# A change to a kernel

A Trainium2 kernel in raw Bass. Each change is traced through the code before it is run; then its result is given, and at the end why.

## The inputs

The reference program's inputs, by name, type and shape:

~~~text
x: float32 [16, 128, 128]
ctx_2048: float32 [16, 128, 256]
itok_Bx1_68_817: int32 [16, 1]
mask_BxS2_if0: int32 [16, 128]
mask_BxS2_fk1: float32 [16, 128]
g_xattn: float32 [4]
g_ffn: float32 [4]
L0_xattn_b: float32 [128]
L0_ffn_Wg: float32 [8, 128]
L0_ffn_bg: float32 [8]
L0_ffn_W1: float32 [8, 512, 128]
L0_ffn_b1: float32 [8, 512]
L0_ffn_W3: float32 [8, 512, 128]
L0_ffn_b3: float32 [8, 512]
L0_ffn_W2: float32 [8, 128, 512]
L0_ffn_b2: float32 [8, 128]
L1_xattn_W_in: float32 [128, 128]
L1_xattn_b_in: float32 [128]
L1_xattn_g_res: float32 [128]
L1_xattn_g_init: float32 [256]
L1_ffn_w1_w: float32 [512, 128]
L1_ffn_w1_s: float32 [512]
L1_ffn_w2_w: float32 [512, 128]
L1_ffn_w2_s: float32 [512]
L1_ffn_h1_w: float32 [512, 512]
L1_ffn_h1_s: float32 [512]
L1_ffn_h2_w: float32 [512, 512]
L1_ffn_h2_s: float32 [512]
L1_ffn_w3_w: float32 [128, 512]
L1_ffn_w3_s: float32 [128]
L2_xattn_W_src: float32 [256, 256]
L2_xattn_b_src: float32 [256]
L2_xattn_W_tgt: float32 [128, 128]
L2_xattn_b_tgt: float32 [128]
L2_xattn_W_out: float32 [128, 256]
L2_xattn_b_out: float32 [128]
L2_ffn_Wg: float32 [128, 8]
L2_ffn_bg: float32 [8]
L2_ffn_W1: float32 [8, 128, 512]
L2_ffn_b1: float32 [8, 512]
L2_ffn_W2: float32 [8, 512, 128]
L2_ffn_b2: float32 [8, 128]
L2_ffn_gamma: float32 [128]
L2_ffn_beta: float32 [128]
L3_xattn_w_qkv: float32 [384, 128]
L3_xattn_w_proj: float32 [128, 128]
L3_xattn_b_proj: float32 [128]
L3_ffn_router_w: float32 [128, 8]
L3_ffn_router_b: float32 [8]
L3_ffn_we_gate: float32 [8, 128, 128]
L3_ffn_we_up: float32 [8, 128, 128]
L3_ffn_we_down: float32 [8, 128, 128]
~~~

## The kernel

This version passes the check below. Parts that the changes do not touch are left out, as marked.

~~~python
from contextlib import ExitStack
import numpy as np
import concourse.bass as bass
from concourse import mybir
F32 = mybir.dt.float32
F32R = mybir.dt.float32r
I32 = mybir.dt.int32
U32 = mybir.dt.uint32
ALU = mybir.AluOpType
ACT = mybir.ActivationFunctionType
AX = mybir.AxisListType
NBAT = 16
# ... lines 13 to 37 left out
class Sig:
    def __init__(self, nc, ctx, name):
        self.sem = ctx.enter_context(nc.semaphore("s_" + name))
        self.base = 0
    def __call__(self, n):
        return self.sem, self.base + n
class Chain:
    def __init__(self, nc, ctx, name):
        self.sem = ctx.enter_context(nc.semaphore("s_" + name))
        self.n = 0
# ... lines 48 to 52 left out
class Names:
    OWN = [f"{n}{i}" for n in ("xg", "ga", "ys") for i in range(4)]
    def __init__(self, nc, ctx):
        self.nc, self.ctx = nc, ctx
        self.made, self.free = {}, []
# ... lines 58 to 69 left out
class Kernel:
    def __init__(self, nc, ctx, A, out):
        self.nc, self.ctx, self.A, self.out = nc, ctx, A, out
        self.sig = Names(nc, ctx)
        self.dv, self.po, self.ac = (Chain(nc, ctx, n) for n in ("dve_chain", "pool_chain", "act_chain"))
# ... lines 75 to 77 left out
        self.PS = [t[:, 512 * i:512 * i + 512] for t in (self.SA, self.SB) for i in range(2)] + \
                  [ctx.enter_context(nc.psum_tensor(f"bank{i}", [128, 512], F32)) for i in range(4, 8)]
        sb = self.sb
        self.X = sb(ctx, "X", [128, NBAT, 128])
        self.CTX = sb(ctx, "CTX", [128, NBAT, 256])
        self.DEP = sb(ctx, "DEP", [128, NBAT, 128])
# ... lines 84 to 95 left out
        self.ST = sb(ctx, "ST", [128, 9, 32])
# ... lines 97 to 103 left out
    def sb(self, stack, name, shape, dt=F32):
        return stack.enter_context(self.nc.sbuf_tensor(name, shape, dt))
# ... lines 106 to 133 left out
    def unused(self, bank, n):
        for _ in range(n):
            self.nc.tensor.transpose(self.PS[bank][:, 0:128], self.ident, self.ident)
# ... lines 137 to 150 left out
        nc, A, sig = self.nc, self.A, self.sig
        sp, act, dve, pool, pe = nc.sync, nc.scalar, nc.vector, nc.gpsimd, nc.tensor
        dv = self.dv
        self.SQ = SQ = self.sb(self.ctx, "SQ", [128, 4, NBAT])
        LI = self.sb(self.ctx, "LI", [128, NBAT], I32)
        CTX, X, BR, VC = self.CTX, self.X, self.BR, self.VC
# ... lines 157 to 159 left out
        act.dma_start(CTX[:, 0:4, :], A["ctx"][:, 0:4, :]).then_inc(sig("ctx0").sem, 16)
# ... lines 161 to 169 left out
        dve, st = self.nc.vector, self.ST[:, slot, :]
# ... lines 171 to 175 left out
        ins.then_inc(self.sig("stats").sem, 1)
    def pool_rsqrt(self, n, slot, k, rms=False, over=1.0):
        pool, rs = self.nc.gpsimd, self.RS[:, slot, :]
        mul, add = (1.0 + LN_EPS, LN_EPS * LN_EPS) if rms else (over, over * LN_EPS)
# ... lines 180 to 189 left out
    def pool_normal(self, n, slot, over, dst, src):
        pool, po, rs, mv = self.nc.gpsimd, self.po, self.RS[:, slot, :], self.ST[:, slot, 0:2]
        pool.wait_ge(*self.sig("stats")(n))
        pool.tensor_scalar(rs[:, 1:2], mv[:, 0:1], -1.0, 1.0, ALU.mult, ALU.mult).then_inc(*po.up())
        pool.tensor_scalar(rs[:, 0:1], mv[:, 1:2], over, over * LN_EPS, ALU.mult, ALU.add).then_inc(*po.up())
        pool.wait_ge(*po.now())
        pool.tensor_tensor(rs[:, 0:1], rs[:, 0:1], self.HALF[:, 0:1], ALU.pow).then_inc(*po.up())
        pool.wait_ge(*po.now())
        return pool.tensor_scalar(dst, src, rs[:, 1:2], rs[:, 0:1], ALU.add, ALU.mult)
class Heads:
    beside = False
    def __init__(self, K, st, tag, HD, NB, NV, extra=0):
        self.K, self.HD, self.NB, self.NV = K, HD, NB, NV
        self.step = 32 // HD
        self.NH = 128 // HD
        self.NG = self.NH // 4
        self.W = 128 * self.NG
        self.P = self.NH * NB // 8
        self.WO = 32 * self.NH
        sb = K.sb
        self.QT = sb(st, f"QT{tag}", [128, 4, self.W])
        self.NM = sb(st, f"NM{tag}", [128, 4, self.NH])
        self.NMT = sb(st, f"NMT{tag}", [self.NH, 2, 128])
        self.EE = sb(st, f"EE{tag}", [128, 2, 2 * self.P, 512])
        self.VV = sb(st, f"VV{tag}", [128, NV, self.WO])
        self.OT = sb(st, f"OT{tag}", [128, 2, self.WO + extra])
        self.ON = sb(st, f"ON{tag}", [128, 2, 160])
# ... lines 217 to 222 left out
        K = self.K
        eng.wait_ge(*K.sig("cp")(16))
        self.constant_rows(eng, self.QT[:, :, :].rearrange("p i w -> p (i w)"), 4 * self.NG, col).then_inc(K.sig("qc").sem, 1)
    def init_values(self):
        pool, K, HD, po = self.K.nc.gpsimd, self.K, self.HD, self.K.po
# ... lines 228 to 233 left out
        act, K, HD, n = self.K.nc.scalar, self.K, self.HD, self.NV * self.WO // 128
# ... lines 235 to 240 left out
    def counts(self):
        n, f = NBAT, NBAT * self.P
        return {"qc": 1, "sums_made": 1, "s1": f, "m1": f, "nm_turned": n, "nmt": n, "s2": f, "ee": f, "pv": n, "ot": n, "o_turned": n,
                "on": n, "part": self.parted} | {f"q{i}": 16 * 4 for i in range(4)} | {f"qm{i}": 16 * 4 for i in range(4)}
# ... lines 245 to 268 left out
        sp, sig = self.K.nc.sync, self.K.sig
# ... lines 270 to 286 left out
        pe, sig = self.K.nc.tensor, self.K.sig
# ... lines 288 to 290 left out
        pe, sig, K = self.K.nc.tensor, self.K.sig, self.K
# ... lines 292 to 336 left out
        pe, sig, NB = self.K.nc.tensor, self.K.sig, self.NB
# ... lines 338 to 347 left out
        pe, sig = self.K.nc.tensor, self.K.sig
# ... lines 349 to 351 left out
        act, sig = self.K.nc.scalar, self.K.sig
# ... lines 353 to 357 left out
        act, sig = self.K.nc.scalar, self.K.sig
# ... lines 359 to 364 left out
        act, sig = self.K.nc.scalar, self.K.sig
# ... lines 366 to 370 left out
        dve, sig, src = self.K.nc.vector, self.K.sig, self.K.SA[:, :]
# ... lines 372 to 383 left out
        dve.tensor_reduce(out, src, AX.X, ALU.max, negate=True).then_inc(sig("m1").sem, 1)
    def dve_out(self, b, T):
        dve, sig, dv, NH, HD = self.K.nc.vector, self.K.sig, self.K.dv, self.NH, self.HD
# ... lines 387 to 398 left out
        pe, sig = self.K.nc.tensor, self.K.sig
# ... lines 400 to 406 left out
        pe, sig = self.K.nc.tensor, self.K.sig
# ... lines 408 to 410 left out
class Heads3(Heads):
    beside = True
    def pe_keys_in(self, b):
        pe, sig = self.K.nc.tensor, self.K.sig
        pe.wait_ge(*sig(f"keys_in{b % 4}")(16 * (b // 4 + 1)))
        if b % 4 == 0:
            pe.wait_ge(*sig(f"context_in{b // 4}")(16))
class Attn0:
    LAST = NBAT + 3
    def __init__(self, K, st, early):
        self.K, self.early = K, early
        self.BMT = K.sb(st, "BMT0", [16, 2, 128])
        self.IT = K.sb(st, "IT0", [16, 1], I32)
        self.ITF = K.sb(st, "ITF0", [16, 1])
        self.B0 = K.sb(st, "B00", [16, 128])
        self.XN = K.sb(st, "XN0", [128, 2, 128])
        self.QC = K.sb(st, "QC0", [128, 2, 128])
        self.EQ, self.SC = (K.sb(st, n, [128, 512]) for n in ("EQ", "SC"))
        self.CB = self.UU = self.EQ
        self.MT = self.SC
        self.H = Heads0(K, st, "0", 8, 1, 4)
        self.KT = K.sb(st, "KT0", [128, 8, 512])
        self.keys_constant(K.nc.vector, 0)
    def keys_constant(self, eng, g):
        K = self.K
        if g < 2:
            eng.wait_ge(*K.sig("cp")(16))
        self.H.constant_rows(eng, self.KT[:, 4 * g:4 * g + 4, :].rearrange("p b k -> p (b k)"), 16, K.cp("kx")).then_inc(K.sig(f"kx{g}").sem, 1)
    def counts(self):
        n = NBAT
        return self.H.counts() | {"stats": n, "xn1": n, "x_turned": n, "qcc": n, "vv": n, "x_done": n,
                                  "key_masks": 16 * 16} | {f"kx{i}": 1 for i in range(2)} | \
            {"bm": 1, "itok": 16, "b0": 16} | {f"{n}{i}": 16 for n in ("x", "ctx") for i in range(1, 4)} | \
            {f"dep{n}": 4 for n in ("", "_eq", "_count", "_cb", "_sc", "_mix", "_mt", "_uu", "_sum", "_ms", "_rs")} | {f"keys_in{i}": 16 for i in range(4)}
# ... lines 445 to 447 left out
    def sp_keys(self, g):
        K, sig, sp = self.K, self.K.sig, self.K.nc.sync
# ... lines 450 to 454 left out
        sp.dma_start(self.KT[0:128:4, c:c + 4, :], K.A["keys"][:, 4 * g:4 * g + 4, :]).then_inc(sig(f"keys_in{g}").sem, 16)
    def sp_masks(self, b0, b1):
        K, sig, sp = self.K, self.K.sig, self.K.nc.sync
# ... lines 458 to 462 left out
        K, H, sig, sp = self.K, self.H, self.K.sig, self.K.nc.sync
# ... lines 464 to 468 left out
        X, CTX = K.X, K.CTX
# ... lines 470 to 489 left out
                sp.dma_start(CTX[:, 4 * g:4 * g + 4, :], K.A["ctx"][:, 4 * g:4 * g + 4, :]).then_inc(sig(f"ctx{g}").sem, 16)
# ... lines 491 to 499 left out
    def pe(self):
        K, H, sig, pe = self.K, self.H, self.K.sig, self.K.nc.tensor
        A, B, C = (K.PS[i][:, :] for i in (5, 6, 7))
        read_a, read_b, read_c = [], [], [sig("bidx")(1)]
        for s in range(0, self.LAST + 1):
# ... lines 505 to 508 left out
            if s < NBAT:
                for r in read_a:
                    pe.wait_ge(*r)
                pe.wait_ge(*sig("xn1")(s + 1))
                pe.transpose(A[:, 0:128], self.XN[:, s % 2, :], K.ident).then_inc(sig("x_turned").sem, 1)
# ... lines 514 to 519 left out
            if 0 <= b4 < NBAT:
                pe.wait_ge(*sig("vv")(b4 + 1))
# ... lines 522 to 551 left out
    def act(self):
        K, H, sig, act = self.K, self.H, self.K.sig, self.K.nc.scalar
        A, C = K.PS[5][:, :], K.PS[7][:, :]
        for s in range(0, self.LAST + 1):
# ... lines 556 to 558 left out
            if s < NBAT:
                act.wait_ge(*sig("x_turned")(s + 1))
# ... lines 561 to 580 left out
        K, sig, dve, dv = self.K, self.K.sig, self.K.nc.vector, self.K.dv
# ... lines 582 to 589 left out
    def dve(self):
        K, H, sig, dve, dv = self.K, self.H, self.K.sig, self.K.nc.vector, self.K.dv
        A, B, C = (K.PS[i][:, :] for i in (5, 6, 7))
        def stats(b):
# ... lines 594 to 632 left out
        K, sig, dve, dv, SQ = self.K, self.K.sig, self.K.nc.vector, self.K.dv, self.K.SQ
# ... lines 634 to 639 left out
    def pool_small(self, s):
        K, sig, pool, po = self.K, self.K.sig, self.K.nc.gpsimd, self.K.po
        if s == 0:
            self.keys_constant(pool, 1)
        if s == 6:
# ... lines 645 to 648 left out
            pool.tensor_scalar(K.br("bproj"), K.br("bproj"), K.TG[:, 3:4], 1.0, ALU.mult, ALU.mult).then_inc(*po.up())
            pool.wait_ge(*po.now())
        if s == 8:
# ... lines 652 to 654 left out
            pool.tensor_scalar(K.WS[:, g0:g1], K.WS[:, g0:g1], K.vc("gres"), 1.0, ALU.mult, ALU.mult).then_inc(*po.up())
            pool.wait_ge(*po.now())
            pool.tensor_scalar(K.WSh[:, :], K.WS[:, 0:WSH], 1.0, 1.0, ALU.mult, ALU.mult).then_inc(sig("ws_hi").sem, 1)
    def dve_depool_start(self, g):
        K, sig, dve, dv = self.K, self.K.sig, self.K.nc.vector, self.K.dv
        st, rs = K.ST[:, 4, :], K.RS[:, 4, :]
# ... lines 661 to 673 left out
        K, sig, dve, dv = self.K, self.K.sig, self.K.nc.vector, self.K.dv
        st, rs = K.ST[:, 4, :], K.RS[:, 4, :]
# ... lines 676 to 688 left out
        K, sig, dve = self.K, self.K.sig, self.K.nc.vector
# ... lines 690 to 697 left out
        K, sig, dve, dv = self.K, self.K.sig, self.K.nc.vector, self.K.dv
# ... lines 699 to 719 left out
    def pool_normal(self, b):
        K, sig, pool = self.K, self.K.sig, self.K.nc.gpsimd
        if b >= 2:
            pool.wait_ge(*sig("x_turned")(b - 1))
        src = K.X[:, b, :].rearrange("p (g u) -> p u g", g=4)
        dst = self.XN[:, b % 2, :].rearrange("p (u g) -> p u g", g=4)
        K.pool_normal(b + 1, b % 4, 8.0, dst, src).then_inc(sig("xn1").sem, 1)
    def pool(self):
        K, H, sig, pool = self.K, self.H, self.K.sig, self.K.nc.gpsimd
# ... lines 729 to 733 left out
        for s in range(0, self.LAST + 1):
# ... lines 735 to 737 left out
            if 0 <= bv < NBAT:
# ... lines 739 to 742 left out
                H.pool_values(bv % 4, K.CTX[:, bv, 128:256], 1.0).then_inc(sig("vv").sem, 1)
# ... lines 744 to 751 left out
class Features:
    def __init__(self, K, XB, banks):
        self.K, self.XB, self.banks = K, XB, banks
    def dve_normal(self, g, n, slot):
        K = self.K
# ... lines 757 to 760 left out
        K, pe = self.K, self.K.nc.tensor
# ... lines 762 to 764 left out
        K, act = self.K, self.K.nc.scalar
# ... lines 766 to 768 left out
        K, dve, c = self.K, self.K.nc.vector, slice(512 * g, 512 * g + 512)
        dve.wait_ge(*K.sig("xt_hi")(n))
        dve.tensor_tensor(K.XTl[:, c], T, K.XTh[:, c].bitcast(F32), ALU.subtract).then_inc(K.sig("xt_lo").sem, 1)
class Early:
    def __init__(self, K, st, tag, raw0, src, WN, parts, behind, bank):
        self.K, self.raw0, self.src, self.WN, self.parts = K, raw0, src, WN, parts
        self.WH = K.sb(st, f"WHE{tag}", [128, WN], F32R)
        self.WL = K.sb(st, f"WLE{tag}", [128, WN], F32R)
        self.XNB = K.sb(st, f"XNB{tag}", [128, 4, 512])
        self.T = K.PS[bank][:, :]
        self.stats_at = {4 * g + 3 + behind: g for g in range(3)}
        self.turn_at = {16: 0, 17: 1, 14 + behind: 2}
# ... lines 781 to 786 left out
        K, dve, dv, st = self.K, self.K.nc.vector, self.K.dv, self.K.ST[:, 5 + g, :]
# ... lines 788 to 793 left out
    def pool_rsqrt(self, g):
        K, pool, po = self.K, self.K.nc.gpsimd, self.K.po
        rs, mv = K.RS[:, 5 + g, :], K.ST[:, 5 + g, 0:8].rearrange("p (b c) -> p b c", c=2)
        pool.wait_ge(*K.sig("f_stats")(g + 1))
        pool.tensor_scalar(rs[:, 4:8], mv[:, :, 0], -1.0, 1.0, ALU.mult, ALU.mult).then_inc(*po.up())
        pool.tensor_scalar(rs[:, 0:4], mv[:, :, 1], 1.0, LN_EPS, ALU.mult, ALU.add).then_inc(*po.up())
        pool.wait_ge(*po.now())
        pool.tensor_tensor(rs[:, 0:4], rs[:, 0:4], K.HALF[:, 0:4], ALU.pow).then_inc(*po.up())
        pool.wait_ge(*po.now())
        pool.tensor_tensor(rs[:, 4:8], rs[:, 4:8], rs[:, 0:4], ALU.mult).then_inc(K.sig("f_rsqrt").sem, 1)
    def act_normal(self, g):
        K, act = self.K, self.K.nc.scalar
# ... lines 806 to 811 left out
        K, pe = self.K, self.K.nc.tensor
# ... lines 813 to 815 left out
        K, act = self.K, self.K.nc.scalar
# ... lines 817 to 819 left out
        K, dve, c = self.K, self.K.nc.vector, slice(512 * g, 512 * g + 512)
# ... lines 821 to 834 left out
        K, dve = self.K, self.K.nc.vector
# ... lines 836 to 848 left out
        K, pool = self.K, self.K.nc.gpsimd
# ... lines 850 to 856 left out
class Router:
    TILES = 23
    def __init__(self, K, st, tag, raw0, wname, bname, gate, tgcol, behind, bank, chunks):
        self.K, self.tag, self.raw0, self.gate, self.tgcol, self.behind = K, tag, raw0, gate, tgcol, behind
        self.wname, self.bname, self.chunks = wname, bname, chunks
        self.T = K.PS[bank][:, :]
        sb = K.sb
# ... lines 864 to 890 left out
    def counts(self):
        return {"r_consts": 1, "f_stats": 4, "f_rsqrt": 4, "xn": 4, "xn_turned": 4, "r_xt": 4, "logits": 4,
                "logits_read": 4, "w_diff": 2, "w_pow": 2, "sums": 2, "ranked": 2, "rank_read": 2, "pos": 2,
                "xn_out0": 32, "xn_out1": 32, "rows": 4, "columns": 4, "listed": 4, "list": 4,
                "t_sel": 2, "t_made": 2, "table": 2, "w_hi": self.chunks, "w_lo": self.chunks}
# ... lines 896 to 898 left out
        K, act = self.K, self.K.nc.scalar
# ... lines 900 to 904 left out
        K = self.K
# ... lines 906 to 909 left out
        K, sp, sig = self.K, self.K.nc.sync, self.K.sig
# ... lines 911 to 917 left out
        K, sp, sig = self.K, self.K.nc.sync, self.K.sig
# ... lines 919 to 942 left out
        K, pe, sig = self.K, self.K.nc.tensor, self.K.sig
# ... lines 944 to 949 left out
        K, pe, sig = self.K, self.K.nc.tensor, self.K.sig
# ... lines 951 to 960 left out
    def pe_rank(self, h, freed):
        K, pe, sig = self.K, self.K.nc.tensor, self.K.sig
        for r in freed:
            pe.wait_ge(*r)
        pe.wait_ge(*sig("sums")(h + 1))
# ... lines 966 to 972 left out
        K, pe, sig, n = self.K, self.K.nc.tensor, self.K.sig, 2 * h + j + 1
# ... lines 974 to 984 left out
        K, pe, sig, T, sel = self.K, self.K.nc.tensor, self.K.sig, self.T, self.SEL[0:64, h, 0:self.TILES]
# ... lines 986 to 1003 left out
        K, act, sig = self.K, self.K.nc.scalar, self.K.sig
# ... lines 1005 to 1013 left out
        K, act, sig = self.K, self.K.nc.scalar, self.K.sig
# ... lines 1015 to 1024 left out
        K, sig, dve = self.K, self.K.sig, self.K.nc.vector
# ... lines 1026 to 1029 left out
        sig, dve, op = self.K.sig, self.K.nc.vector, self.dve_small
# ... lines 1031 to 1045 left out
    def dve_second(self, h):
        sig, dve, op, rm, b = self.K.sig, self.K.nc.vector, self.dve_small, self.RM, slice(8 * h, 8 * h + 8)
# ... lines 1048 to 1054 left out
        dve.tensor_reduce(self.OREP[:, :].rearrange("p (e i) -> p e i", e=E8),
                          o.rearrange("p b e -> p e b").unsqueeze(2).to_broadcast([128, E8, 8, 8]), AX.X,
                          ALU.add).then_inc(sig("sums").sem, 1)
    def dve_weights(self, h):
        K, sig, dve, op = self.K, self.K.sig, self.K.nc.vector, self.dve_small
# ... lines 1060 to 1071 left out
        K, sig, dve, op = self.K, self.K.sig, self.K.nc.vector, self.dve_small
# ... lines 1073 to 1088 left out
        K, sig, dve, n = self.K, self.K.sig, self.K.nc.vector, 2 * h + j
# ... lines 1090 to 1097 left out
        K, sig, dve, n = self.K, self.K.sig, self.K.nc.vector, 2 * h + j + 1
# ... lines 1099 to 1156 left out
    def pool(self, s):
        K, pool, po, sig = self.K, self.K.nc.gpsimd, self.K.po, self.K.sig
# ... lines 1159 to 1161 left out
        if g is not None:
            rs, mv = K.RS[:, 5 + g, :], K.ST[:, 5 + g, 0:8].rearrange("p (b c) -> p b c", c=2)
            pool.wait_ge(*sig("f_stats")(g + 1))
            pool.tensor_scalar(rs[:, 4:8], mv[:, :, 0], -1.0, 1.0, ALU.mult, ALU.mult).then_inc(*po.up())
            pool.tensor_scalar(rs[:, 0:4], mv[:, :, 1], 1.0, LN_EPS, ALU.mult, ALU.add).then_inc(*po.up())
            pool.wait_ge(*po.now())
            pool.tensor_tensor(rs[:, 0:4], rs[:, 0:4], K.HALF[:, 0:4], ALU.pow).then_inc(*po.up())
            pool.wait_ge(*po.now())
# ... lines 1170 to 1219 left out
class Experts:
    def __init__(self, K, st, early, tag, wname, bname, gate, chunks, NW, NC):
# ... lines 1222 to 1241 left out
    def counts(self):
        n, w = 32 * self.chunks, self.parts + 7 * self.n_split
        return {"f_stats": 4, "f_rsqrt": 4, "xn": 4, "xn_turned": 4, "xt_hi": 4, "xt_lo": 4, "logits": 4, "logits_read": 1,
                "w_diff": 1, "w_pow": 1, "cw": 1, "c_turned": 1, "ctt": 1, "cw_out": 16, "w_hi": w, "w_lo": w,
                "h1": n, "sg": n, "second": n, "lt": 4, "l_turned": 1, "f_turned": 4,
                "f_read": 4} | {f"cbs{s}": 16 * ((31 - s) // self.NC + 1) for s in range(self.NC)}
# ... lines 1248 to 1388 left out
class Routed:
    HALF = Router.TILES
    NT = 2 * Router.TILES
    def __init__(self, K, st, router, bank, target):
        self.K, self.R, tag = K, router, router.tag
        sb = K.sb
        router.T = K.PS[bank][:, :]
        self.IDX, self.ETU, self.EC, self.TB = router.IDX, router.ETU, router.EC, router.TB
        self.XG = sb(st, f"XG{tag}", [128, 4, 128])
        self.XH, self.XL = (sb(st, f"X{n}{tag}", [128, 2, 128], F32R) for n in "HL")
        self.ONE = sb(st, f"ONE{tag}", [128, 4, 128], F32R)
        self.BRAW = sb(st, f"BRAW{tag}", [128, max(self.NB, 1024)])
        self.BI = sb(st, f"BI{tag}", [128, self.NB], F32R)
        self.SG = sb(st, f"SG{tag}", [128, 2, 512])
        self.Y = K.Y
        self.sums = Sums(K, self.BRAW[:, 0:1024].rearrange("p (b j d) -> p b j d", b=4, j=2), 0, 8, target)
        K.ys = self.ys = [K.nc.dram_tensor(f"ys{tag}{h}", (self.HALF * 128, 128), F32, kind="Internal").ap() for h in range(2)]
    def counts(self):
        n = self.NT
        return self.R.counts() | self.sums.counts() | {
            "b_raw": 16, "bi_hi": 1, "bi": 1, "xt_done": n, "xh": n, "xl": n, "one": n, "h1": n, "sg": n, "t_turned": n,
            "second": n, "y": n, "y_pos": 2} | \
            {f"xg{i}": 16 * len(range(i, n, 4)) for i in range(4)} | {f"ys{i}": 16 * len(range(i, n, 3)) for i in range(3)}
# ... lines 1412 to 1434 left out
    def pool_lead(self, t):
        pass
# ... lines 1437 to 1440 left out
    def dve_lead(self, i):
        pass
# ... lines 1443 to 1653 left out
class Routed0(Routed):
    NB = 1152
    def __init__(self, K, st, router):
        super().__init__(K, st, router, 5, lambda b: K.X[:, b, :])
        self.W2 = K.sb(st, "W20", [128, E8, 4, 256], F32R)
        self.TT = K.sb(st, "TT0", [128, 2, 512])
        self.ST = K.sb(st, "ST0", [128, 2, 512], F32R)
        self.raw2 = router.raw0 + 8
        for n in range(2):
            K.raw_freed[self.raw2 + n] = K.sig("w2_lo")(2 * n + 2)
        K.raw_freed[self.raw2 + 2] = K.sig("w2_lo_p")(2)
        self.lead = K.lead
# ... lines 1666 to 1673 left out
    def pool_lead(self, t):
        if t == 37:
            self.lead.pool_rsqrt(1, 0, True)
        if t == 43:
            self.lead.pool_rsqrt(2, 4, False)
# ... lines 1679 to 1694 left out
    def dve_lead(self, i):
        L = self.lead
        if i == 35:
            L.dve_stats(1, 0)
        if i == 39:
            L.dve_lo(1)
        if i == 41:
            L.dve_residual()
        if i == 45:
            L.dve_lo(2)
    def counts(self):
        n = self.NT
        return super().counts() | Lead.counts() | {"h2": n, "tt": n, "st": n, "w2_hi": 8, "w2_lo": 6, "w2_lo_p": 2} | {"w2_in": 16}
# ... lines 1708 to 1787 left out
                      self.W2[:, bass.DynSlice(v, 1), k, :].rearrange("p o d -> p (o d)"), start=(k == 0), stop=False)
        pe.matmul(y[:, 0:128], self.ONE[:, t % 4, :], self.BI[:, 1024:1152], start=False, stop=True).then_inc(sig("second").sem, 1)
class Routed2(Routed):
    NB = 640
# ... lines 1792 to 1801 stand in the diff
    def first_done(self, t):
        return self.K.sig("h1")(t + 1)
    def pe_first(self, t, v):
        K, pe, sig = self.K, self.K.nc.tensor, self.K.sig
# ... lines 1806 to 1816 left out
    def pe_units(self, t):
        K, pe, sig = self.K, self.K.nc.tensor, self.K.sig
        pe.wait_ge(*sig("sg")(t + 1))
        if t >= 2:
            pe.wait_ge(*sig("sl")(t - 1))
        K.turn4(pe, K.PS[4 + t % 2], self.SG[:, t % 2, :]).then_inc(sig("t_turned").sem, 1)
    def act_units(self, t):
# ... lines 1824 to 1827 left out
        act.copy(self.SH[:, t % 2, :], K.PS[4 + t % 2][:, :]).then_inc(sig("sh").sem, 1)
    def dve_units(self, t):
        K, dve, sig = self.K, self.K.nc.vector, self.K.sig
        dve.wait_ge(*sig("sh")(t + 1))
        dve.tensor_tensor(self.SL[:, t % 2, :], K.PS[4 + t % 2][:, :], self.SH[:, t % 2, :].bitcast(F32), ALU.subtract).then_inc(sig("sl").sem, 1)
    def pe_second(self, t, v):
# ... lines 1834 to 1837 left out
        pe.wait_ge(*sig("sl")(t + 1))
# ... lines 1839 to 1845 left out
class Experts3(Experts):
# ... lines 1847 to 1850 left out
    early, late = 7, {8: 7}
    def __init__(self, K, st, early):
        super().__init__(K, st, early, "3", "Wr3", "rb3", False, 1, 3, 8)
        self.SG = K.sb(st, "SG3", [128, 3, 512])
        self.TC = K.DEP[:, :, :].rearrange("p (n b) d -> p n (b d)", n=4)
        self.WD = K.sb(st, "WD3", [128, E8, 128])
        self.HID = K.sb(st, "HID3", [128, NBAT, 512])
    def counts(self):
        n = len(self.seq)
        return super().counts() | {"h2": n, "prod": n, "tc": n, "fin": 4, "wd": 16}
# ... lines 1861 to 1878 left out
    def summed(i):
# ... lines 1880 to 1992 left out
class Sums:
    def __init__(self, K, home, first, n, target):
        self.K, self.GA, self.first, self.n, self.target = K, home, first, n, target
        self.homes = home.shape[1]
    def counts(self):
        return {"summed": self.n} | {f"ga{i}": 32 * len(range(i, self.n, 4)) for i in range(4)}
    def pool(self, b):
# ... lines 2000 to 2003 left out
        if k >= self.homes:
            pool.wait_ge(*sig("summed")(k - self.homes + 1))
# ... lines 2006 to 2008 left out
    def dve(self, b):
# ... lines 2010 to 2015 left out
        dve.scalar_tensor_tensor(out=x, in0=self.GA[:, k % self.homes, 1, :], scalar=K.W[:, 1, b:b + 1], in1=x, op0=ALU.mult,
                                 op1=ALU.add).then_inc(sig("summed").sem, 1)
class Lead:
    def __init__(self, K, st):
        self.K = K
        flat = K.CTX[:, :, :].rearrange("p b d -> p (b d)")
        self.XB, self.LP = (flat[:, 512 * i:512 * i + 512] for i in range(2))
        self.XH, self.XL = (K.sb(st, f"LD{n}", [128, 512], F32R)[:, :] for n in "HL")
        self.T = K.PS[5][:, :]
    @staticmethod
    def counts():
        return {"l_stats": 2, "l_rsqrt": 2, "l_xn": 2, "l_turned": 2, "l_hi": 2, "l_lo": 2, "l_win": 1, "l_read": 1}
# ... lines 2028 to 2035 left out
    def pool_rsqrt(self, n, slot, rms):
        K, pool, po = self.K, self.K.nc.gpsimd, self.K.po
# ... lines 2038 to 2040 left out
        pool.tensor_scalar(rs[:, 4:8], mv[:, :, 0], -1.0, 1.0, ALU.mult, ALU.mult).then_inc(*po.up())
        pool.tensor_scalar(rs[:, 0:4], mv[:, :, 1], mul, add, ALU.mult, ALU.add).then_inc(*po.up())
        pool.wait_ge(*po.now())
        pool.tensor_tensor(rs[:, 0:4], rs[:, 0:4], K.HALF[:, 0:4], ALU.pow).then_inc(*po.up())
        pool.wait_ge(*po.now())
# ... lines 2046 to 2087 left out
class Mlp:
# ... lines 2089 to 2091 left out
    def __init__(self, K, st, raw0):
        self.K, self.raw0 = K, raw0
        K.features(st, "1")
        self.sums = Sums(K, K.sb(st, "GA0", [128, 8, 2, 128]), 8, 8, lambda b: K.X[:, b, :])
        self.W1H = K.sb(st, "W1H", [128, 5632], F32R)
        self.W1L = K.sb(st, "W1L", [128, 5632], F32R)
        self.HH = [K.sb(st, n, [128, 4, 2, 512], F32R) for n in ("HH", "HH2")]
        self.S = K.sb(st, "GG", [128, 4, 512])
        self.P = K.sb(st, "GP", [128, 2, 512])
        self.LP = K.sb(st, "LP", [128, 512])
        XB = K.sb(st, "XB", [128, 512])
        self.F = Features(K, [XB] * NGRP, None)
        for k in range(self.PIECES):
            K.raw_freed[raw0 + k] = K.sig("w1_lo")(2 * (k + 1))
    def counts(self):
        return self.sums.counts() | {
            "stats": 6, "rsqrt": 6, "xn": 6, "xn_turned": 6, "xt_hi": 6, "xt_lo": 6, "win": 3, "w1_hi": 16, "w1_lo": 16,
            "m_h": 64, "m_act": 52, "m_prod": 16, "m_hi": 48, "m_lo": 48, "m_y": 4, "m_turned": 4, "m_x": 4}
# ... lines 2110 to 2240 left out
    def dve_stats1(self, g):
        K, sig, dve = self.K, self.K.sig, self.K.nc.vector
        if g >= 2:
            dve.wait_ge(*sig("summed")(4 * g - 4))
# ... lines 2245 to 2260 left out
    def dve(self):
        K, sig, dve, F = self.K, self.K.sig, self.K.nc.vector, self.F
        self.dve_w1(0, 4)
        for g in range(NGRP):
# ... lines 2265 to 2285 left out
            for a in range(4, 12):
                self.dve_low(12 * g + a, self.S[:, (13 * g + a) % 4, :], self.HH[1 if a < 8 else 0][:, a % 4, :, :])
                self.dve_next_w1(g, a)
                if f < NGRP:
# ... lines 2290 to 2293 left out
                    elif a == 8:
                        F.dve_normal(f, 2 * f, 4 + f)
                    elif a == 11:
# ... lines 2297 to 2308 left out
    def pool(self):
        K, sig, pool = self.K, self.K.sig, self.K.nc.gpsimd
        for g in range(NGRP):
            f = g + 1
            for a in range(12):
# ... lines 2314 to 2320 left out
                if a == 3 and f < NGRP:
                    K.pool_rsqrt(2 * f - 1, f, 4, rms=True)
                if a in (3, 5, 7, 11) and g + 2 < NGRP:
                    self.sums.pool(4 * (g + 2) + (3, 5, 7, 11).index(a))
# ... lines 2325 to 2341 stand in the diff
    LAST = NBAT + 4
    BIAS = "bout"
    def __init__(self, K, st, early):
        self.K, self.early = K, early
        sb = K.sb
        self.XN = sb(st, "XN4", [128, 2, 128])
        self.FC = sb(st, "FC4", [128, 2, 256])
        self.FT = sb(st, "FT4", [128, 7, 128])
        self.TV = sb(st, "TV4", [128, 2, 128])
        self.KT = sb(st, "KT4", [128, NBAT, 256])
        self.FK = K.DEP
        self.F16 = sb(st, "F164", [16, 128])
        self.NEG = sb(st, "NEG4", [16, 128])
        self.BQ = sb(st, "BQ4", [128, 1])
        self.KQ = sb(st, "KQ4", [128, 2, 2, 128])
        self.H = Heads2(K, st, "4", 16, 1, 4, extra=128)
        pool, sig = K.nc.gpsimd, K.sig
        K.nc.sync.dma_start(self.F16[:, :], K.A["fk16"]).then_inc(sig("fk").sem, 16)
        K.nc.sync.dma_start(self.FK[:, :, :].rearrange("p b k -> p (b k)"),
                            K.A["fkrow"].to_broadcast([128, 2048])).then_inc(sig("fk").sem, 16)
        pool.tensor_scalar(K.wt("Wtgt"), K.wt("Wtgt"), 0.25, 1.0, ALU.mult, ALU.mult)
        pool.tensor_scalar(self.BQ[:, :], K.vc("bq"), 0.25, 1.0, ALU.mult, ALU.mult).then_inc(sig("quarter").sem, 1)
    def counts(self):
        n = NBAT
        return self.H.counts() | {"stats": n, "vv": n, "xn1": n, "x_biased": n, "x_turned": n, "ft": n, "kq": n, "kqc": n,
                                  "quarter": 1, "kx": 1, "neg": 1, "key_masks": 64,
                                  "proj": n, "tv": n, "outp": n, "x_done": n, "pv": n + 1,
                                  "ot": n + 1, "fk": 32} | {f"keys_in{i}": 16 * 4 for i in range(4)}
    def sp(self):
# ... lines 2371 to 2377 left out
        for s in range(0, self.LAST + 1):
            b1 = s - 1
            if s < NBAT:
# ... lines 2381 to 2385 left out
                H.sp_rows(self.KT[0:128:2, s, :], self.KQ[:, s % 2, 0, :], sig(f"keys_in{s % 4}").sem)
# ... lines 2387 to 2390 left out
    def pe(self):
        K, H, sig, pe = self.K, self.H, self.K.sig, self.K.nc.tensor
        A, B, C, O = (K.PS[i][:, :] for i in (5, 6, 7, 4))
# ... lines 2394 to 2397 left out
        for s in range(0, self.LAST + 1):
# ... lines 2399 to 2411 left out
            if 0 <= b4:
# ... lines 2413 to 2417 left out
                if b4 < NBAT:
                    pe.wait_ge(*sig("vv")(b4 + 1))
# ... lines 2420 to 2452 left out
    def pe_turns(self, s):
# ... lines 2454 to 2458 left out
        pe.wait_ge(*sig("xn1")(s + 1))
        pe.transpose(A[:, 256:384], self.XN[:, s % 2, :], K.ident).then_inc(sig("x_turned").sem, 1)
    def act(self):
        K, H, sig, act = self.K, self.H, self.K.sig, self.K.nc.scalar
        A, O = K.PS[5][:, :], K.PS[4][:, :]
# ... lines 2464 to 2481 left out
    def act_features(self, s):
        K, sig, act, A = self.K, self.K.sig, self.K.nc.scalar, self.K.PS[5][:, :]
        act.wait_ge(*sig("x_turned")(s + 1))
# ... lines 2485 to 2489 left out
        act.copy(self.FT[:, s % 7, :], A[:, 256:384]).then_inc(sig("ft").sem, 1)
# ... lines 2491 to 2502 left out
    def dve(self):
# ... lines 2504 to 2510 left out
        for s in range(0, self.LAST + 1):
# ... lines 2512 to 2520 left out
            elif 0 <= b5:
                dve.wait_ge(*sig("outp")(b5 + 1))
            if s < NBAT:
                dve.wait_ge(*sig("proj")(s + 1))
                if s >= 2:
                    dve.wait_ge(*sig("vv")(s - 1))
# ... lines 2527 to 2531 left out
            self.early.dve(s)
    def pool(self):
        K, H, sig, pool = self.K, self.H, self.K.sig, self.K.nc.gpsimd
        self.pool_xn(0)
        H.constant_rows(pool, self.KT[:, :, :].rearrange("p b k -> p (b k)"), 32, K.cp("kx")).then_inc(sig("kx").sem, 1)
        self.pool_xn(1)
        H.init_values()
        for s in range(0, self.LAST + 1):
            if s + 2 < NBAT:
                self.pool_xn(s + 2)
            if s < NBAT:
                pool.wait_ge(*sig("tv")(s + 1))
                if s >= 4:
# ... lines 2545 to 2587 stand in the diff
        dve.scalar_tensor_tensor(out=K.X[:, b, :], in0=r, scalar=K.RS[:, slot, 0:1], in1=K.X[:, b, :], op0=ALU.mult,
# ... lines 2589 to 2594 stand in the diff
    def sp_keys(self, g):
        K, sig, sp = self.K, self.K.sig, self.K.nc.sync
        sp.wait_ge(*sig(f"kx{g}")(1))
# ... lines 2598 to 2604 stand in the diff
        K, H, sig, sp = self.K, self.H, self.K.sig, self.K.nc.sync
        self.sp_keys(0)
        for s in range(0, self.LAST + 1):
            b2 = s - 2
            if s == 4:
                self.early.sp()
            if 1 <= s < 4:
                self.sp_keys(s)
            if s < NBAT:
# ... lines 2614 to 2618 left out
                elif s == 0:
                    sp.wait_ge(*sig("qc")(1))
                H.sp_rows(self.KT[0:128:4, NBAT + s % 4, :], self.KQ[:, s % 2, 128:256], sig(f"keys_in{s % 4}").sem)
                H.sp_queries(s, self.KQ[:, s % 2, 0:128])
            if 0 <= b2 < NBAT:
                H.sp_largest(b2)
    def pe(self):
        K, H, sig, pe = self.K, self.H, self.K.sig, self.K.nc.tensor
# ... lines 2627 to 2633 stand in the diff
            moving = lambda r, c: self.KT[r, b1 % NBAT:own1 + 1:own1 - b1 % NBAT, c:c + 128]
            keys = lambda kb, r, c: self.KT[r, own3 if kb else b3 % NBAT, c:c + 128]
            slots = [b4 % 4, 4 + b4 % 4]
            def scores(j):
                H.pe_scores(j, b1, moving, b3, keys)
            def values(h):
                if 0 <= b4 < NBAT:
                    if h == 0:
                        pe.wait_ge(*sig("vv")(b4 + 1))
                        pe.wait_ge(*sig("vself")(b4 + 1))
                        if b4 >= 1:
                            pe.wait_ge(*sig("ot")(b4))
                    ins = H.pe_values(b4, slots, h, h + 4)
                    if h == 12:
                        ins.then_inc(sig("pv").sem, 1)
# ... lines 2649 to 2655 stand in the diff
                unused(8)
            scores(0)
            if 0 < s < 4:
                unused(4)
# ... lines 2660 to 2672 left out
            if 0 < s < 3:
                unused(4)
            if s < NBAT:
                f = self.FT[:, s % 2, :]
# ... lines 2677 to 2685 left out
            if 0 < s < 4:
                unused(4)
# ... lines 2688 to 2691 left out
            if 0 <= b5:
# ... lines 2693 to 2695 left out
                pe.matmul(C[:, 256:384], self.UT[:, b5 % 2, :], K.wt("Wproj"), start=True, stop=True).then_inc(sig("outp").sem, 1)
# ... lines 2697 to 2704 left out
    def act(self):
        K, H, sig, act = self.K, self.H, self.K.sig, self.K.nc.scalar
        A, B, C = (K.PS[i][:, :] for i in (5, 6, 7))
        H.act_values()
        for s in range(0, self.LAST + 1):
# ... lines 2710 to 2714 left out
            if s < NBAT:
                act.wait_ge(*sig("x_turned")(s + 1))
                if s >= 2:
                    act.wait_ge(*sig("proj")(s - 1))
                act.copy(self.FT[:, s % 2, :], A[:, 0:128]).then_inc(sig("ft").sem, 1)
# ... lines 2720 to 2724 left out
            if 0 <= b5:
                if b5 >= 2:
                    act.wait_ge(*sig("outp")(b5 - 1))
                act.copy(self.UT[:, b5 % 2, :], C[:, 128:256]).then_inc(sig("ut").sem, 1)
            exps(1)
            if s < NBAT:
# ... lines 2731 to 2734 left out
                act.copy(self.KQ[:, s % 2, :], B[:, 0:256]).then_inc(sig("kqc").sem, 1)
# ... lines 2736 to 2739 left out
            self.early.act(s)
    def dve(self):
        K, H, sig, dve, dv = self.K, self.H, self.K.sig, self.K.nc.vector, self.K.dv
        A, B, C = (K.PS[i][:, :] for i in (5, 6, 7))
# ... lines 2744 to 2763 stand in the diff
                self.dve_sum(s + 3)
            largest(2)
            if s < NBAT:
                dve.wait_ge(*sig("proj")(s + 1))
# ... lines 2768 to 2771 left out
                dve.tensor_copy(H.rows(H.VV[:, 4 + s % 4, :])[:, :, 0:8],
                                A[:, 128:256].rearrange("p (h d) -> p h d", d=8)).then_inc(sig("vself").sem, 1)
            if 0 <= b5:
                self.dve_result(b5, C[:, 256:384], 3)
            if s + 3 < NBAT:
                self.dve_shift(s + 3)
# ... lines 2778 to 2782 left out
            if s < 3:
                self.keys_constant(dve, 1 + s)
            self.early.dve(s)
    def pool(self):
# ... lines 2787 to 2797 stand in the diff
                self.sums.pool(s + 4)
            if s + 3 < NBAT:
                self.pool_root(s + 3)
            if s + 2 < NBAT:
                self.pool_xn(s + 2)
            if s < NBAT:
                if s >= 4:
                    pool.wait_ge(*sig("pv")(s - 3))
                H.pool_values(s % 4, K.CTX[:, s, 128:256], 1.0).then_inc(sig("vv").sem, 1)
            self.early.pool(s)
# ... lines 2808 to 2813 left out
def first_two(K):
    with ExitStack() as both:
        router = Router0(K, both, "0", 0, "Wg0", "bg0", True, 4, 4, 6, 16)
        with ExitStack() as st:
            P = Attn0(K, st, router)
            programs(P)
            K.end_phase(P.counts())
        with ExitStack() as st:
            P = Routed0(K, st, router)
            programs(P)
            K.end_phase(P.counts())
def third_two(K):
    with ExitStack() as both:
        router = Router2(K, both, "2", 19, "Wg2", "bg2", False, None, 5, 6, 16)
        with ExitStack() as st:
            P = Attn2(K, st, router)
            programs(P)
            K.end_phase(P.counts())
        with ExitStack() as st:
            P = Routed2(K, st, router)
            programs(P)
            K.end_phase(P.counts())
def last_two(K):
    with ExitStack() as both:
        K.features(both, "3")
        early = Early(K, both, "3", 27, K.A["w3"], 256, 2, 5, 5)
        with ExitStack() as st:
            P = Attn3(K, st, early)
            programs(P)
            K.end_phase(P.counts())
        with ExitStack() as st:
            P = Experts3(K, st, early)
            programs(P)
            P.sp_out()
def flamingo_kernel(nc, A, out):
    with ExitStack() as ctx:
        K = Kernel(nc, ctx, A, out)
        K.setup()
        with ExitStack() as lead:
            K.lead = Lead(K, lead)
            first_two(K)
            with ExitStack() as st:
# ... lines 2856 to 2861 stand in the diff
    f = np.float32
    dt = float(-np.log(-np.expm1(f(-1e-3))))
    a, bc = float(np.exp(f(-dt))), float(np.exp(f(-1e-3)))
    i = np.arange(128)
# ... lines 2866 to 2946 left out
~~~

## The check

Each version is built for the chip and then run in the instruction-level simulator with its race detector on. The run must end, and the outputs must be finite and agree with the reference within bounds. A version can fail by a data race, a semaphore race, a deadlock, NaN or inf, wrong values, a read of memory that it has not written, or a refusal by the build. The simulator fills memory that was never written with NaN and refuses most reads of bytes that still belong to an earlier tile. The race detector takes semaphore waits and drains, with what follows from them, as order. Queue order serves between TensorE's matmuls and transposes, except in the row-tile case below; on another engine it does not order a compute instruction's write after an earlier compute instruction's read, whatever the distance. It also counts as data races, when nothing orders them, two engines on one PSUM bank and 32-partition quadrant, reads included; two matmuls from different row tiles of one tiling mode into one bank and quadrant; and two Pool instructions in which different Q7 cores both read or both write the same 16 partitions, the cores being counted from each operand's start partition. A wait on an engine's compute instruction covers its earlier compute instructions. Most reads of SBUF or PSUM bytes last written under another tensor's name are refused, padding included.

## Change 1, to the kernel above

~~~diff
--- before.py
+++ after.py
@@ -1792,10 +1792,22 @@
     def __init__(self, K, st, router):
         super().__init__(K, st, router, 3, lambda b: K.DEP[:, b, :])
         self.sums.n = 6
+        self.lead = Lead3(K)
         self.SH, self.SL = (K.sb(st, f"SU{n}2", [128, 2, 512], F32R) for n in "HL")
     def counts(self):
         n = self.NT
-        return super().counts() | {"sh": n, "sl": n}
+        return super().counts() | Lead3.counts() | {"sh": n, "sl": n}
+    def pool_lead(self, t):
+        if 40 <= t < 43:
+            self.lead.pool_root(t - 40)
+        if t in (43, 44):
+            self.lead.pool_xn(t - 43)
+    def dve_lead(self, i):
+        if i in (37, 38, 39):
+            self.lead.dve_shift(i - 37)
+            self.lead.dve_sum(i - 37)
+        if i in (43, 44, 45):
+            self.lead.dve_mixed(i - 43)
     def sum_of(self, t):
         b = super().sum_of(t)
         return b if b is not None and b < 6 else None
@@ -2325,17 +2337,19 @@
                 if a == 7 and f < NGRP:
                     K.pool_rsqrt(2 * f, 4 + f, 4)
 class Projected:
+    MIXED, MADE = 0, 0
     def pool_xn(self, b):
         K, sig, pool = self.K, self.K.sig, self.K.nc.gpsimd
         if b >= 2:
             pool.wait_ge(*sig("x_turned")(b - 1))
-        K.pool_normal(b + 1, b % 4, 1.0, self.XN[:, b % 2, :], K.X[:, b, :]).then_inc(sig("xn1").sem, 1)
-        pool.wait_ge(*sig("xn1")(b + 1))
+        K.pool_normal(b + 1 - self.MIXED, b % 4, 1.0, self.XN[:, b % 2, :], K.X[:, b, :]).then_inc(sig("xn1").sem, 1)
+        pool.wait_ge(*sig("xn1")(b + 1 - self.MADE))
         pool.tensor_tensor(K.X[:, b, :], K.X[:, b, :], K.br(self.BIAS), ALU.add).then_inc(sig("x_biased").sem, 1)
     def dve_result(self, b, T, col):
         K, sig, dve = self.K, self.K.sig, self.K.nc.vector
         dve.wait_ge(*sig("outp")(b + 1))
-        dve.wait_ge(*sig("x_biased")(b + 1))
+        if b >= self.MADE:
+            dve.wait_ge(*sig("x_biased")(b + 1 - self.MADE))
         dve.scalar_tensor_tensor(out=K.X[:, b, :], in0=T, scalar=K.TG[:, col:col + 1],
                                  in1=K.X[:, b, :], op0=ALU.mult, op1=ALU.add).then_inc(sig("x_done").sem, 1)
 class Attn2(Projected):
@@ -2545,43 +2559,38 @@
                     pool.wait_ge(*sig("pv")(s - 3))
                 H.pool_values(s % 4, self.TV[:, s % 2, :], K.MK[:, s:s + 1]).then_inc(sig("vv").sem, 1)
             self.early.pool(s)
-class Attn3(Projected):
-    LAST = NBAT + 4
+class Mixed(Projected):
     BIAS = "bproj"
-    def __init__(self, K, st, early):
-        self.K, self.early = K, early
-        sb = K.sb
-        self.XN = sb(st, "XN6", [128, 2, 128])
-        self.FT = sb(st, "FT6", [128, 2, 128])
-        self.UT = sb(st, "UT6", [128, 2, 128])
-        self.KQ = sb(st, "KQ6", [128, 2, 256])
-        self.H = Heads3(K, st, "6", 8, 2, 8)
-        self.KT = sb(st, "KT6", [128, NBAT + 4, 512])
-        self.sums = Sums(K, K.sb(st, "GA2", [128, 8, 2, 128]), 6, 10, lambda b: K.DEP[:, b, :])
+    first_sum = 6
+    @staticmethod
+    def slot(b):
+        return 5 if b == 2 else (4, 8)[b % 2]
     def dve_shift(self, b):
         K, dve = self.K, self.K.nc.vector
         dve.tensor_tensor(K.X[:, b, :], K.X[:, b, :], K.GB[:, 1, :], ALU.add).then_inc(*K.dv.up())
     def dve_sum(self, b):
-        K, sig, dve, dv, slot = self.K, self.K.sig, self.K.nc.vector, self.K.dv, (4, 8)[b % 2]
-        if b >= 6:
+        K, sig, dve, dv, slot = self.K, self.K.sig, self.K.nc.vector, self.K.dv, self.slot(b)
+        if b >= self.first_sum:
             self.sums.dve(b)
         st = K.ST[:, slot, :]
-        if b >= 6:
-            dve.wait_ge(*sig("summed")(b - 5))
+        if b < 3:
+            dve.wait_ge(*sig("summed")(b + 1))
+        elif b >= self.first_sum:
+            dve.wait_ge(*sig("summed")(b - self.first_sum + 1))
         dve.bn_stats(st[:, 8:14], K.DEP[:, b, :]).then_inc(*dv.up())
         dve.wait_ge(*dv.now())
         dve.bn_aggr(st[:, 0:2], st[:, 8:14]).then_inc(sig("e_stats").sem, 1)
     def pool_root(self, b):
-        K, sig, pool, po, slot = self.K, self.K.sig, self.K.nc.gpsimd, self.K.po, (4, 8)[b % 2]
+        K, sig, pool, po, slot = self.K, self.K.sig, self.K.nc.gpsimd, self.K.po, self.slot(b)
         rs = K.RS[:, slot, 0:1]
-        pool.wait_ge(*sig("e_stats")(b + 1))
+        pool.wait_ge(*sig("e_stats")(b + 1 - self.MIXED))
         pool.tensor_scalar(rs, K.ST[:, slot, 1:2], 1.0, LN_EPS, ALU.mult, ALU.add).then_inc(*po.up())
         pool.wait_ge(*po.now())
         pool.tensor_tensor(rs, rs, K.HALF[:, 0:1], ALU.pow).then_inc(sig("e_rsqrt").sem, 1)
     def dve_mixed(self, b):
-        K, sig, dve, dv, slot = self.K, self.K.sig, self.K.nc.vector, self.K.dv, (4, 8)[b % 2]
+        K, sig, dve, dv, slot = self.K, self.K.sig, self.K.nc.vector, self.K.dv, self.slot(b)
         r = K.DEP[:, b, :]
-        dve.wait_ge(*sig("e_rsqrt")(b + 1))
+        dve.wait_ge(*sig("e_rsqrt")(b + 1 - self.MIXED))
         dve.scalar_tensor_tensor(out=r, in0=r, scalar=K.ST[:, slot, 0:1], in1=K.GB[:, 0, :], op0=ALU.subtract,
                                  op1=ALU.mult).then_inc(*dv.up())
         dve.wait_ge(*dv.now())
@@ -2589,6 +2598,25 @@
                                  op1=ALU.add).then_inc(*dv.up())
         dve.wait_ge(*dv.now())
         K.dve_stats(b % 4, [K.X[:, b, :]])
+class Lead3(Mixed):
+    def __init__(self, K):
+        self.K, self.XN = K, K.XN6
+    @staticmethod
+    def counts():
+        return {"e_stats": 3, "e_rsqrt": 3, "stats": 3, "xn1": 2, "x_biased": 2}
+class Attn3(Mixed):
+    LAST = NBAT + 4
+    MIXED, MADE = 3, 2
+    def __init__(self, K, st, early):
+        self.K, self.early = K, early
+        sb = K.sb
+        self.XN = K.XN6
+        self.FT = sb(st, "FT6", [128, 2, 128])
+        self.UT = sb(st, "UT6", [128, 2, 128])
+        self.KQ = sb(st, "KQ6", [128, 2, 256])
+        self.H = Heads3(K, st, "6", 8, 2, 8)
+        self.KT = sb(st, "KT6", [128, NBAT + 4, 512])
+        self.sums = Sums(K, K.sb(st, "GA2", [128, 8, 2, 128]), 6, 10, lambda b: K.DEP[:, b, :])
     def keys_constant(self, eng, g):
         K = self.K
         self.H.constant_rows(eng, self.KT[:, 4 * g:4 * g + 4, :].rearrange("p b k -> p (b k)"), 16, K.cp("kx")).then_inc(K.sig(f"kx{g}").sem, 1)
@@ -2598,7 +2626,7 @@
         sp.dma_start(self.KT[0:128:4, 4 * g:4 * g + 4, :], K.A["keys"][:, 4 * g:4 * g + 4, :]).then_inc(sig(f"context_in{g}").sem, 16)
     def counts(self):
         n = NBAT
-        return self.H.counts() | self.sums.counts() | {"e_stats": n, "e_rsqrt": n, "scaled_q": 1, "stats": n, "vv": n, "vself": n, "xn1": n, "x_biased": n, "x_turned": n,
+        return self.H.counts() | self.sums.counts() | {"e_stats": n - 3, "e_rsqrt": n - 3, "scaled_q": 1, "stats": n - 3, "vv": n, "vself": n, "xn1": n - 2, "x_biased": n - 2, "x_turned": n,
                                   "u_turned": n, "ft": n, "ut": n, "kq": n, "kqc": n, "proj": n, "outp": n,
                                   "x_done": n} | {f"keys_in{i}": 16 * 4 for i in range(4)} | {f"kx{i}": 1 for i in range(5)} | {f"context_in{i}": 16 for i in range(4)}
     def sp(self):
@@ -2627,7 +2655,7 @@
         A, B, C = (K.PS[i][:, :] for i in (5, 6, 7))
         read_a, read_b, read_c = [], [sig("scaled_q")(1)], []
         unused = lambda n: K.unused(4, n)
-        unused(80)
+        unused(16)
         for s in range(0, self.LAST + 1):
             b1, b2, b3, b4, b5 = (s - i for i in range(1, 6))
             own1, own3 = NBAT + b1 % 4, NBAT + b3 % 4
@@ -2649,7 +2677,8 @@
             if s < NBAT:
                 for r in read_a:
                     pe.wait_ge(*r)
-                pe.wait_ge(*sig("xn1")(s + 1))
+                if s >= self.MADE:
+                    pe.wait_ge(*sig("xn1")(s + 1 - self.MADE))
                 pe.transpose(A[:, 0:128], self.XN[:, s % 2, :], K.ident).then_inc(sig("x_turned").sem, 1)
                 read_a = [sig("ft")(s + 1)]
             if s < 3:
@@ -2744,20 +2773,13 @@
         self.keys_constant(dve, 4)
         self.keys_constant(dve, 0)
         H.constant_rows(dve, H.QT[:, :, :].rearrange("p i w -> p (i w)"), 16, 0.0).then_inc(sig("qc").sem, 1)
-        for b in range(3):
-            self.dve_shift(b)
-        self.dve_sum(0)
-        self.dve_sum(1)
-        self.dve_mixed(0)
-        self.dve_sum(2)
-        self.dve_mixed(1)
         for s in range(0, self.LAST + 1):
             b1, b4, b5 = s - 1, s - 4, s - 5
             def largest(j):
                 if 0 <= b1 < NBAT:
                     H.dve_max(b1, j)
             largest(0)
-            if s + 2 < NBAT:
+            if 3 <= s + 2 < NBAT:
                 self.dve_mixed(s + 2)
             largest(1)
             if s + 3 < NBAT:
@@ -2787,11 +2809,6 @@
         K, H, sig, pool = self.K, self.H, self.K.sig, self.K.nc.gpsimd
         pool.tensor_scalar(K.wt("Wqkv", 0, 128), K.wt("Wqkv", 0, 128), 8.0 ** -0.5, 1.0, ALU.mult, ALU.mult).then_inc(
             sig("scaled_q").sem, 1)
-        self.pool_root(0)
-        self.pool_root(1)
-        self.pool_xn(0)
-        self.pool_root(2)
-        self.pool_xn(1)
         pool.wait_ge(*sig("sums_made")(1))
         for s in range(0, self.LAST + 1):
             if 6 <= s + 4 < NBAT:
@@ -2856,6 +2873,7 @@
                 P = Mlp(K, st, 11)
                 programs(P)
                 K.end_phase(P.counts())
+        K.XN6 = K.sb(ctx, "XN6", [128, 2, 128])
         third_two(K)
         last_two(K)
 def constants():
~~~

### Trace

1. Hunks in order.
 - Routed2: makes `Lead3(K)`, adds its counts, and adds `pool_lead` (t 40–44) and `dve_lead` (i 37–39, 43–45). These touch K.X, K.DEP, ST/RS slots, K.XN6 and the semaphores e_stats, e_rsqrt, stats, xn1, x_biased.
 - Projected: `MIXED, MADE` offset the waits on stats, xn1 and x_biased. `dve_result` skips its wait for b < MADE.
 - Attn3's methods move to Mixed, with `slot(b)` and a `summed` wait for b < 3.
 - Lead3 is new. Attn3 uses MIXED=3, MADE=2, K.XN6 and smaller counts.
 - Attn3 pe: `unused(80)` becomes `unused(16)`, and the xn1 wait applies only for s >= 2.
 - Attn3 dve and pool: the preambles for batches 0–2 go.
 - XN6 becomes a tensor of `ctx`, allocated after Mlp.

2. Counts of the phases. In Routed2, `dve_sum` runs for 0, 1, 2 (e_stats 3), `pool_root` for 0–2 (e_rsqrt 3), `dve_mixed` for 0–2 (stats 3), and `pool_xn` for 0, 1 (xn1 2, x_biased 2). Lead3.counts gives the same. Does the dictionary union overwrite a key? The Router's keys are f_stats and xn, and Routed's and Sums' keys also differ, so none is lost. In Attn3, `dve_sum(s + 3)` gives 3..15, 13 = n-3. `dve_mixed` under `3 <= s + 2 < NBAT` gives 3..15, 13. `pool_root` gives 13. `pool_xn(s + 2)` gives 2..15, 14 = n-2. These match.

3. Offsets, first trips of Attn3. `pool_root(3)` at s=0 waits e_stats(3+1-3)=1, the increment of `dve_sum(3)`. `dve_mixed(3)` at s=1 waits e_rsqrt(1). `pool_xn(2)` at s=0 waits stats(0), already met, and that is right because mixed(2) ran in the phase before. It then increments xn1 to 1 and waits xn1(2+1-2)=1. PE s=2 waits xn1(1). `dve_result(2)` waits x_biased(1). Middle, b=9: e_stats(7), stats(7), xn1(8). Last, b=15: stats(13), xn1(14), x_biased(14). All equal the totals of step 2.

4. XN6: does PE at s=0 and s=1 read written bytes? `pool_xn(0)` and `pool_xn(1)` wrote XN6[:,0] and [:,1] in Routed2 under the same tensor, now held by `ctx`; `K.end_phase` stands between. `pool_xn(2)` overwrites half 0 only after x_turned(1), the transpose of s=0; `pool_xn(3)` overwrites half 1 after x_turned(2). Nothing there reads a dead name.

5. Slots in Routed2. All three sums precede the mixes. With the old rule b=2 would have rewritten slot 4 while pool_root(0) might still read it; `slot` gives 4, 8, 5. Do 5 and 8 meet the Router's `K.ST[:, 5 + g, :]`, g 0..3? Those feed f_rsqrt, then the normalised rows, ranks and lists. Tiles of the second half need the list that follows from groups 2 and 3, so at i=37 and later the accesses of group 3 lie behind the tile data that DVE has waited for; those of group 0 fall in Attn2, before the phase end. Normal slots b%4 = 0, 1, 2 belong to the attention phase before. In Attn3 slot 5 next serves Early, after the barrier.

6. Hazards inside Lead3. `dve_shift(0)` writes X and raises dv. `dve_sum(0)` waits summed(1), then bn_stats reads DEP. `dve_mixed(0)` rewrites DEP in place. Is that write ordered after the read by bn_stats? It waits e_rsqrt(1), whose Pool producer waited e_stats(1) from bn_aggr, later on DVE; the wait covers the earlier read. X from the shift is covered by the dv waits. On Pool, `pool_normal` reads X after stats(1); the bias write to X waits xn1(1). The Trainium skill's GPSIMD page says consecutive Pool instructions are no barrier between cores, and the po waits here separate each dependent pair; all operands start at partition 0 over 128 partitions.

7. Other users of X and DEP in Routed2. The target of its sums is DEP[:, b, :]; batches 0–2 are touched by `dve_mixed` only after their own sum. X of batches 0–2 was last written by Attn2, with Router group 0 reading it before the tiles. K.GB is read in the old Attn3 DVE preamble with no wait in front of it in that method, so it was ready by that phase; its loading line is left out. `bproj` was scaled in the first phase (`pool_small`, s == 6), so Lead3 adds the scaled value.

8. Does `summed(1..3)` come before i=37..39 on DVE itself? DVE would otherwise wait for its own later instruction. The super `sum_of` is left out. In Routed0 the lead's `dve_stats(1, 0)` sits at i=35 over the first group of four X batches, which puts that phase's sums of those batches by then. Sums 0, 1, 2 likely precede 37 here too.

9. Cycle between Pool and DVE. Pool t=40..42 waits for DVE i=37..39, three trips behind. DVE i=43 waits e_rsqrt(1) from Pool t=40, DVE 44 from 41, DVE 45 from 42. Pool t=43 waits stats(1) from DVE i=43, and t=44 waits stats(2) from i=44: the distance is zero. Would DVE reach i=44 without Pool work that follows the lead at t=44? NT is 46 and XG and ONE have four buffers, so Pool's gathers have room to run ahead, but the line giving their offset is left out. Routed0 keeps distance two (t=37 after i=35). No printed line makes DVE i=43 or 44 need Pool work beyond those trips; this stays the main doubt.

10. Do both loops reach the trips? Routed0 uses Pool t=43 and DVE i=45, and NT is 46, so t=44 fits a loop over the tiles.

11. Removed waits in Attn3. PE at s=0 and s=1 no longer waits xn1; the operands come from the earlier phase and bank 5's earlier users are behind the phase end. `unused(16)` only writes fewer transposes to bank 4. Pool keeps `sums_made`, and DVE's dv waits stand with each pair. `dve_sum(3)` reads DEP[3], finished among the six sums of Routed2. For b=6, `summed(1)` in Attn3 is its own sum.

12. Space: XN6 is 2*128*4 = 1024 bytes per partition, neutral in Attn3 but new in Attn2, Routed2 and Experts3. The total cannot be formed from printed lines. The `ctx` tensor is entered after the Mlp stack has closed, so nesting holds.

13. Weighing: counts, offsets, slots and ownership agree. The riskiest new access is the rewriting of DEP and X in Routed2, closed by `dve.wait_ge(*sig("e_rsqrt")(b + 1 - self.MIXED))` and the `summed(b + 1)` wait. A deadlock at Pool t=43/44 is possible but not shown. The forecast is a pass, with deadlock the first alternative.

Verdict before the run: it passes the check (chance of passing: 73 in 100).

### Result

The version passed the check. It also gave the right result on a Trainium2 chip.

## Why change 1 passed

A near version failed with a data race:

~~~text
RaceCondition: Single-core race (core 0)
WRITE(ST) without proper synchronization with prior op READ(ST) which is Pool instruction #547, but this WRITE is only synchronized with Pool instructions through #509.
Prior Instruction I-11745 :  PL TensorScalarPtr wait:S[s_qm3]>=81 out=[dt.float32@RS_set+32:[[72, 128], [1, 1]]] in=[dt.float32@ST_set+129:[[288, 128], [1, 1]], 1, 0.00001] op0=AluOpType.mult reverse0=False op1=AluOpType.add reverse1=False apply_transpose=False is_tensor_scalar_addr=False is_scalar_tensor_tensor=False is_tensor_tensor_scan=False negate_second_output=False  update:S[s_pool_chain]++1
[cut]
~~~

From that version to this one:

~~~diff
--- before.py
+++ after.py
@@ -2563,9 +2563,12 @@
     BIAS = "bproj"
     first_sum = 6
+    @staticmethod
+    def slot(b):
+        return 5 if b == 2 else (4, 8)[b % 2]
     def dve_shift(self, b):
         K, dve = self.K, self.K.nc.vector
         dve.tensor_tensor(K.X[:, b, :], K.X[:, b, :], K.GB[:, 1, :], ALU.add).then_inc(*K.dv.up())
     def dve_sum(self, b):
-        K, sig, dve, dv, slot = self.K, self.K.sig, self.K.nc.vector, self.K.dv, (4, 8)[b % 2]
+        K, sig, dve, dv, slot = self.K, self.K.sig, self.K.nc.vector, self.K.dv, self.slot(b)
         if b >= self.first_sum:
             self.sums.dve(b)
@@ -2579,5 +2582,5 @@
         dve.bn_aggr(st[:, 0:2], st[:, 8:14]).then_inc(sig("e_stats").sem, 1)
     def pool_root(self, b):
-        K, sig, pool, po, slot = self.K, self.K.sig, self.K.nc.gpsimd, self.K.po, (4, 8)[b % 2]
+        K, sig, pool, po, slot = self.K, self.K.sig, self.K.nc.gpsimd, self.K.po, self.slot(b)
         rs = K.RS[:, slot, 0:1]
         pool.wait_ge(*sig("e_stats")(b + 1 - self.MIXED))
@@ -2586,5 +2589,5 @@
         pool.tensor_tensor(rs, rs, K.HALF[:, 0:1], ALU.pow).then_inc(sig("e_rsqrt").sem, 1)
     def dve_mixed(self, b):
-        K, sig, dve, dv, slot = self.K, self.K.sig, self.K.nc.vector, self.K.dv, (4, 8)[b % 2]
+        K, sig, dve, dv, slot = self.K, self.K.sig, self.K.nc.vector, self.K.dv, self.slot(b)
         r = K.DEP[:, b, :]
         dve.wait_ge(*sig("e_rsqrt")(b + 1 - self.MIXED))
~~~

The easiest place to break was the statistics slot of batch 2. In Routed2, `dve_lead` calls `dve_sum(0)`, `dve_sum(1)` and `dve_sum(2)` at i = 37, 38, 39, all before the first `dve_mixed` at i = 43. With `(4, 8)[b % 2]`, batch 2 shares slot 4 with batch 0. Nothing on DVE waits e_rsqrt before `dve_sum(2)`, so its write of slot 4 is not ordered after `pool_root(0)` reads `K.ST[:, slot, 1:2]`. `return 5 if b == 2 else (4, 8)[b % 2]` gives 4, 8, 5.

The near version lacks that method. Its message names the read: ST at element 129 = 4·32 + 1, output RS, scalars 1 and 0.00001. That is the first `tensor_scalar` of `pool_root` on slot 4. The writing instruction is cut, but the two versions differ only in the slot of batch 2, and of the two writes of `dve_sum(2)` only `bn_aggr`, into `st[:, 0:2]`, covers element 129; `bn_stats` writes `st[:, 8:14]`. By the check, the race detector takes semaphore waits and drains, with what follows from them, as order, and none orders this write after that read.

In the old Attn3 the order was `dve_sum(1)`, `dve_mixed(0)`, `dve_sum(2)`: the e_rsqrt wait in `dve_mixed(0)` covered the read. Later batches keep it too: `dve_mixed(s + 2)` precedes `dve_sum(s + 3)`, so mixed(4) stands before sum(6).

The trace in hindsight. The forecast was right. Step 5 decided it: it saw that the old rule would let batch 2 rewrite slot 4 while `pool_root(0)` might read it, and that `slot` gives 4, 8, 5. Steps 8 and 9 rested on left-out lines (`sum_of`, the gathers' offset), step 7 on the unseen load of K.GB, and step 5's account of the Router's use of slots 5 and 8 on lines partly left out; step 12 could not form the space total. The pass settles these for the build and simulator: no deadlock at Pool t = 43 and 44, no race on slots 5 and 8, and enough space. The chip run gave the right result as well.

To carry over. When paired per-batch work is moved so that several producers run before the first consumer wait, recount how many scratch slots are live at once, and check that a wait orders each slot's rewrite after the other engine's last read.
